# Two gated layers of cross-attention and mixture-of-experts over 64 batches

A Trainium2 kernel in raw Bass, and a series of changes to it. Each change is traced through the code, then its result is given.

The kernel keeps 64 batches of 64 tokens in SBUF as `c.x` and passes them through `stage_attention0`, `stage_experts0`, `stage_attention1` and `stage_experts1`. Each stage gives every engine its own instruction stream, and ordering between engines comes from counted semaphores: `then_inc` on the producer and `need` or `wait_ge` on the consumer. The stages walk over octets of eight batches, and in the first three an octet's head (normalisation, in `stage_experts0` also routing logits) runs one octet ahead of its core. In `stage_experts0` a step `k = o * CH + ch` handles a pair of experts: `gate_up` fills the PSUM banks `G` and `U`, `gelu` and `hidden` build `hid`, `down` fills `DN`, `expert_out` copies it with a bias to `eo`, and `combine` accumulates `OUT` over the octet's eight steps. `finish` then adds `OUT` to the residual, while `M0` and `M1` carry the dispatch and combine weights of the coming steps.

## The kernel

This version passes the check below. Parts that the changes do not touch are left out, as marked.

~~~python
from contextlib import ExitStack
import concourse.bass as bass
from concourse import mybir
F32 = mybir.dt.float32
F32R = mybir.dt.float32r
U8 = mybir.dt.uint8
U32 = mybir.dt.uint32
ALU = mybir.AluOpType
ACT = mybir.ActivationFunctionType
AX = mybir.AxisListType
P = 128
BATCHES = 64
SEQ = 64
D = 128
PAIRS = BATCHES // 2
OB = 8
OP = OB // 2
OT = OB * SEQ
OCTETS = BATCHES // OB
EPS = 1e-5
RMS_EPS = 1e-8
MASKED = -1e30
def need(eng, sem, count):
    if isinstance(count, int) and count <= 0:
        return
    eng.wait_ge(sem, count)
def walk(eng, body):
# ... lines 28 to 33 left out
    body(OCTETS - 1, 1)
def has_core(o):
    return not (isinstance(o, int) and o < 0)
def has_head(o):
    return not (isinstance(o, int) and o >= OCTETS - 1)
def column(vector):
    return vector.rearrange("(d a) -> d a", a=1)
def all_rows(vector):
    return vector.partition_broadcast(P)
def over(ap, n, at):
    ap = ap.unsqueeze(at)
    shape = list(ap.shape)
    shape[at] = n
    return ap.to_broadcast(shape)
class Chip:
    def __init__(self, nc, ins, out, keep):
# ... lines 50 to 59 left out
        self.stored = keep.enter_context(nc.semaphore("out_stored"))
    def sb(self, ctx):
        def make(name, shape, dt=F32):
            return ctx.enter_context(self.nc.sbuf_tensor(name, shape, dt))
        return make
    def bank(self, ctx, name, shape=None, banks=1):
        shape = shape or [P, 512 * banks]
        return ctx.enter_context(self.nc.psum_tensor(name, shape, F32))
    def sem(self, ctx):
# ... lines 69 to 72 left out
        def make(name):
            sems.append(self.nc.alloc_semaphore(name=name))
            return sems[-1]
        ctx.callback(clear)
        return make
def product3(pe, out, stationary, moving, start=True, stop=True, **more):
    pe.matmul(out, stationary[0], moving[0], start=start, stop=False, **more)
    pe.matmul(out, stationary[0], moving[1], start=False, stop=False, **more)
    return pe.matmul(out, stationary[1], moving[0], start=False, stop=stop, **more)
# ... lines 82 to 92 left out
        def _(sp):
            for q in range(4):
                s = slice(q * PAIRS // 4, (q + 1) * PAIRS // 4)
                sp.dma_start(c.x[:, s, :], tokens(ins["x"])[:, s, :]).then_inc(loaded[q], 16)
            for g in range(4):
                src = ins["g_ffn" if g % 2 else "g_xattn"][g // 2:g // 2 + 1]
                sp.dma_start(graw[:, g:g + 1], src.partition_broadcast(P)).then_inc(gate_loaded, 16)
        @block.gpsimd
        def _(pool):
            pool.memset(c.ident[:], 0.0).then_inc(zeroed, 1)
            pool.wait_ge(zeroed, 1)
            pool.affine_select(out=c.ident[:], in_=c.ident[:], compare_op=ALU.not_equal, fill=1.0, base=0,
                               pattern=[[-1, P]], channel_multiplier=1)
        @block.scalar
        def _(act):
            act.wait_ge(gate_loaded, 64)
            act.activation(c.gates[:], graw[:], ACT.Tanh)
        @block.vector
        def _(dve):
            for t in range(PAIRS):
                if t % (PAIRS // 4) == 0:
                    dve.wait_ge(loaded[t // (PAIRS // 4)], 16)
                dve.bn_stats(c.bn[:, t, :], c.x[:, t, :])
def stage_attention0(c):
    nc, ins = c.nc, c.ins
    HEADS, DH = 2, 64
    with ExitStack() as ctx:
# ... lines 120 to 125 left out
        cols = sb("norm_cols0", [P, 4])
        gam = sb("qk_gamma0", [P, 2])
        gam_raw = sb("q_gamma_raw0", [P, 1])
        bout = sb("b_out0", [P, D])
        gbout = sb("gated_b_out0", [P, D])
        mask_raw = sb("mask_raw", [1, BATCHES * SEQ], U8)
        bias = sb("mask_bias", [1, BATCHES * SEQ])
        ones = sb("ones_row0", [1, P])
        xh, ch = sb("x_hat0", [P, OP, D]), sb("ctx_hat0", [P, OP, D])
        kvin = sb("kv_in0", [P, OB, P])
        lat = sb("latents0", [P, OP, P])
        kv = [sb(f"kv0_{i}", [P, OB, 2 * D]) for i in range(2)]
        q = sb("q0", [P, OP, D])
        sq_k, sq_q = sb("sq_k", [P, OB, D]), sb("sq_q", [P, OP, D])
# ... lines 140 to 150 left out
        X, K = c.bank(ctx, "psX", [P, OB, P], 2), c.bank(ctx, "psK", [P, OB // 2, 2 * D], 2)
        S, T = c.bank(ctx, "psS", [P, OB, P], 2), c.bank(ctx, "psT", [P, OB, P], 2)
# ... lines 153 to 158 left out
        block = ctx.enter_context(nc.Block())
        def half_of(g):
            return slice(g * OB // 2, (g + 1) * OB // 2)
        @block.sync
        def _(sp):
            for n in range(4):
                r = slice(n * PAIRS // 4, (n + 1) * PAIRS // 4)
                sp.dma_start(ctx_sb[:, r, :], tokens(ins["ctx_1024"])[:, r, :]).then_inc(ctx_loaded[n], 16)
            for n, name in enumerate(("ln_x_g", "ln_x_b", "ln_l_g", "ln_l_b")):
                sp.dma_start(cols[:, n:n + 1], column(ins["L0_xattn_" + name])).then_inc(s["cols_loaded"], 16)
            for h in range(HEADS):
                r = slice(h * DH, (h + 1) * DH)
                sp.dma_start(gam_raw[r, :], column(ins["L0_xattn_q_gamma"])).then_inc(s["cols_loaded"], 16)
                sp.dma_start(gam[r, 1:2], column(ins["L0_xattn_k_gamma"])).then_inc(s["cols_loaded"], 16)
            sp.dma_start(bout[:], all_rows(ins["L0_xattn_b_out"])).then_inc(s["cols_loaded"], 16)
            sp.dma_start(w_q[:], ins["L0_xattn_W_q"]).then_inc(s["wq_loaded"], 16)
            sp.dma_start(w_kv[:], ins["L0_xattn_W_kv"]).then_inc(s["wq_loaded"], 16)
            sp.dma_start(w_out[:], ins["L0_xattn_W_out"]).then_inc(s["wq_loaded"], 16)
            sp.dma_start(mask_raw[:], ins["mask_BxS2_bk0"].rearrange("(a b) k -> a (b k)", a=1)
                         ).then_inc(s["mask_loaded"], 16)
        @block.gpsimd
        def _(pool):
            pool.memset(ones[:], 1.0).then_inc(s["ones_ready"], 1)
            for i in range(2):
                pool.memset(qT[i][:], 0.0).then_inc(s["zeroed"], 1)
            pool.wait_ge(s["cols_loaded"], 16 * 9)
            pool.tensor_scalar(gam[:, 0:1], gam_raw[:], float(DH) ** -0.5, None, ALU.mult).then_inc(s["gam_ready"], 1)
            pool.tensor_scalar(gbout[:], bout[:], c.gates[:, 0:1], None, ALU.mult).then_inc(s["gbout_ready"], 1)
            pool.wait_ge(s["mask_loaded"], 16)
            pool.tensor_copy(bias[:], mask_raw[:]).then_inc(s["bias_a"], 1)
            pool.wait_ge(s["bias_a"], 1)
            pool.tensor_scalar(bias[:], bias[:], -MASKED, MASKED, ALU.mult, ALU.add).then_inc(s["mask_ready"], 1)
            pool.wait_ge(s["gbout_ready"], 1)
            def body(o, par):
                if has_core(o):
                    for g in range(2):
                        need(pool, s["row_inv"], 2 * o + g + 1)
                        r = half_of(g)
                        pool.tensor_tensor(pr[:, r, :], pr[:, r, :], over(rs[:, r], P, 2), ALU.mult
                                           ).then_inc(s["probs_normed"], 1)
                if has_core(o):
                    need(pool, s["x_hat"], o + 1)
                    xo = c.x[:, bass.ds(4 * o, OP), :]
                    pool.tensor_tensor(xo, xo, over(gbout[:], OP, 1), ALU.add).then_inc(s["x_biased"], 1)
            walk(pool, body)
        @block.vector
        def _(dve):
# ... lines 206 to 218 left out
            dve.wait_ge(s["inv_done"], 2)
            def finish(o):
                need(dve, s["out_proj"], o + 1)
                need(dve, s["x_biased"], o + 1)
                xo = c.x[:, bass.ds(4 * o, OP), :]
                dve.scalar_tensor_tensor(fresh[:], T[:, 0:OP, :], c.gates[:, 0:1], xo, ALU.mult, ALU.add
                                         ).then_inc(s["x_new"], 1)
                keep_fresh(c, dve, o, fresh, bn, s["x_new"], s["bn"])
            def body(o, par):
# ... lines 228 to 242 left out
                if has_core(o):
                    need(dve, s["pt"], o)
                    for g in range(2):
                        r = half_of(g)
                        need(dve, s["sim"], 2 * o + g + 1)
                        dve.tensor_reduce(nmax[:, r], S[:, r, :], AX.X, ALU.max, negate=True).then_inc(s["neg_max"], 1)
                        need(dve, s["neg_max"], 2 * o + g + 1)
                        dve.tensor_tensor(pr[:, r, :], S[:, r, :], over(nmax[:, r], P, 2), ALU.add
                                          ).then_inc(s["shifted"], 1)
                    for g in range(2):
                        r = half_of(g)
                        need(dve, s["exped"], 2 * o + g + 1)
                        dve.tensor_reduce(rs[:, r], pr[:, r, :], AX.X, ALU.add).then_inc(s["row_sum"], 1)
                        need(dve, s["row_sum"], 2 * o + g + 1)
                        dve.reciprocal(rs[:, r], rs[:, r]).then_inc(s["row_inv"], 1)
                if has_head(o):
# ... lines 259 to 271 left out
                    need(dve, s["root"], h + 1)
                    dve.tensor_scalar(root[:], root[:], RMS_EPS, None, ALU.max).then_inc(s["root_max"], 1)
                    need(dve, s["root_max"], h + 1)
                    dve.reciprocal(root[:], root[:]).then_inc(s["root_inv"], 1)
# ... lines 276 to 282 left out
                    dve.tensor_tensor(qn[:].rearrange("p b (h d) -> p (b h) d", h=HEADS),
                                      q[:].rearrange("p b (h d) -> p (b h) d", h=HEADS),
                                      over(root[:, 16:24], DH, 2), ALU.mult).then_inc(s["qn"], 1)
            walk(dve, body)
            finish(OCTETS - 1)
        @block.scalar
        def _(act):
# ... lines 290 to 295 left out
            def body(o, par):
                h = o + 1
                if has_head(o):
# ... lines 299 to 301 left out
                    act.activation(kvin[:, :, SEQ:P], X[:, OP:OB, :].rearrange("p t (b n) -> p (t b) n", b=2),
                                   ACT.Identity, bias=cols[:, 3:4], scale=cols[:, 2:3]).then_inc(s["kv_in"], 1)
                    act.activation(lat[:], X[:, OP:OB, :], ACT.Identity, bias=cols[:, 3:4], scale=cols[:, 2:3]
                                   ).then_inc(s["kv_in"], 1)
                    act.activation(kvin[:, :, 0:SEQ], X[:, 0:OP, :].rearrange("p t (b n) -> p (t b) n", b=2),
                                   ACT.Identity, bias=cols[:, 1:2], scale=cols[:, 0:1]).then_inc(s["kv_in"], 1)
                if has_core(o):
                    for g in range(2):
# ... lines 310 to 325 left out
                if has_core(o):
                    need(act, s["pt"], o + 1)
                    need(act, s["av"], o)
                    for g in range(2):
                        act.copy(pT[:, half_of(g), :], T[:, half_of(g), :]).then_inc(s["probsT"], 1)
                if has_head(o):
                    need(act, s["sum_sq"], 3 * h + 3)
# ... lines 333 to 335 left out
                if has_core(o):
                    need(act, s["av"], o + 1)
                    need(act, s["out_proj"], o)
                    act.copy(oT[0:DH, :, :], S[0:DH, :, 0:SEQ])
                    act.copy(oT[DH:P, :, :], S[DH:P, :, SEQ:P]).then_inc(s["oT_ready"], 1)
                if has_head(o):
                    need(act, s["kt"], h + 1)
                    need(act, s["sim"], 2 * (h - 1))
                    act.activation(kT[1 - par][:], X[:], ACT.Identity, scale=gam[:, 1:2]).then_inc(s["kT_ready"], 1)
                    need(act, s["qt"], h + 1)
                    for hd in range(HEADS):
# ... lines 347 to 354 left out
        def _(pe):
            pe.wait_ge(s["wq_loaded"], 48)
            def body(o, par):
# ... lines 358 to 365 left out
                        last = pe.transpose(X[:, OP + p, :], xh[:, p, :], c.ident[:])
                    last.then_inc(s["tx"], 1)
                if has_core(o):
                    need(pe, s["kT_ready"], o + 1)
                    need(pe, s["qT_ready"], o + 1)
                    if isinstance(o, int) and o == 0:
                        pe.wait_ge(s["ones_ready"], 1)
                        pe.wait_ge(s["mask_ready"], 1)
                    need(pe, s["oT_ready"], o)
                    for b in range(OB):
                        pe.matmul(S[:, b, :], qT[par][:, b, :], kT[par][:, b, :], start=True, stop=False)
                        last = pe.matmul(S[:, b, 0:SEQ], ones[:], bias[0:1, bass.ds((8 * o + b) * SEQ, SEQ)],
                                         start=False, stop=True)
                        if b % (OB // 2) == OB // 2 - 1:
                            last.then_inc(s["sim"], 1)
                if has_head(o):
                    need(pe, s["kv_in"], 3 * h + 3)
                    need(pe, s["qT_ready"], h)
                    for b in range(OB // 2):
                        last = pe.matmul(K[:, b, :], kvin[:, b, :], w_kv[:], start=True, stop=True)
                    last.then_inc(s["kv_proj"], 1)
# ... lines 387 to 423 left out
def stage_experts0(c):
    nc, ins = c.nc, c.ins
    E, F = 16, 2 * P
    CH = E // 2
    EH = 2 * E
    LAST = CH * OCTETS - 1
    with ExitStack() as ctx:
# ... lines 431 to 448 left out
        dn = sb("dispatch", [P, OP, P])
        ct = [sb(f"combineT{i}", [P, OP, P]) for i in range(2)]
        sl = [[sb(f"slots_{n}{i}", [P, 2, OB, SEQ], F32R) for n in ("hi", "lo")] for i in range(2)]
        gel = [sb(f"gelu{i}", [P, OT]) for i in range(2)]
        hid = [sb(f"hidden{i}", [P, 2, OT]) for i in range(2)]
        eo = [sb(f"expert_out{i}", [P, OP, D]) for i in range(2)]
        fresh, bn = sb("x_fresh1", [P, OP, D]), sb("bn_b", [P, OP, 6])
        G = [c.bank(ctx, f"psG{i}") for i in range(2)]
        U = [c.bank(ctx, f"psU{i}") for i in range(2)]
        OUT, DN = c.bank(ctx, "psOut", [P, OP, D]), c.bank(ctx, "psDown", [P, OP, D])
        M = c.bank(ctx, "psM", [P, 2, 512], 2)
        M0 = M[:, 0, :]
        M1 = M[:, 1, :].rearrange("p (t s) -> p t s", t=OP)
# ... lines 462 to 475 left out
        wu_raw = ca[1][:].rearrange("p t n -> p (t n)").rearrange("p (e f) -> p e f", e=E)
        def exists(o, ch, ahead):
            return not isinstance(o, int) or 0 <= CH * o + ch + ahead <= LAST
        @block.sync
        def _(sp):
            sp.dma_start(se_raw, ins["L0_ffn_slot_embeds"].rearrange("e s d -> (e s) d")
                         .rearrange("(c p) d -> p c d", p=P)).then_inc(s["slots_loaded"], 16)
            for n, name in enumerate(("slot_g", "slot_b")):
                sp.dma_start(slot_cols[:, n:n + 1], column(ins["L0_ffn_" + name])).then_inc(s["vecs_loaded"], 16)
            sp.dma_start(slot_cols[:, 2:3], all_rows(ins["L0_ffn_scale"])).then_inc(s["vecs_loaded"], 16)
            sp.dma_start(ng[:], all_rows(ins["L0_ffn_norm_g"])).then_inc(s["vecs_loaded"], 16)
            sp.dma_start(nb[:], all_rows(ins["L0_ffn_norm_b"])).then_inc(s["vecs_loaded"], 16)
            for n, name in enumerate(("bg", "bu")):
                sp.dma_start(b_rows[:, n, :], ins["L0_ffn_" + name].rearrange("e (h f) -> (e h) f", h=2)
                             ).then_inc(s["rows_loaded"], 16)
            sp.dma_start(wg_raw, ins["L0_ffn_Wg"].rearrange("e d f -> d e f")).then_inc(s["wg_loaded"], 16)
            sp.dma_start(wu_raw, ins["L0_ffn_Wu"].rearrange("e d f -> d e f")).then_inc(s["wu_loaded"], 16)
            sp.dma_start(wd[:], ins["L0_ffn_Wd"].rearrange("e (h f) o -> f e h o", h=2)).then_inc(s["wd_loaded"], 16)
            for e in range(2):
                sp.dma_start(bd[e * SEQ:(e + 1) * SEQ, :, :],
                             ins["L0_ffn_bd"].rearrange("(c e) d -> e c d", e=2)[e].partition_broadcast(SEQ)
                             ).then_inc(s["wd_loaded"], 16)
        @block.gpsimd
        def _(pool):
            pool.wait_ge(s["vecs_loaded"], 16 * 5)
            pool.tensor_scalar(slot_gb[:], slot_cols[:, 0:2], slot_cols[:, 2:3], None, ALU.mult
                               ).then_inc(s["slot_gb"], 1)
            def body(o, par):
                for ch in range(CH):
                    k = o * CH + ch
                    if ch == 0 and has_head(o):
                        need(pool, s["x_hat"], o + 2)
                        need(pool, s["sl"], 8 * o)
                        need(pool, s["tx"], o)
                        t = xn[1 - par]
                        pool.tensor_tensor(t[:], xh[:], over(ng[:], OP, 1), ALU.mult).then_inc(s["x_scaled"], 1)
                        need(pool, s["x_scaled"], o + 2)
                        pool.tensor_tensor(t[:], t[:], over(nb[:], OP, 1), ALU.add).then_inc(s["x_normed"], 1)
                    if exists(o, ch, 2):
                        need(pool, s["lb_inv"], k + 3)
                        e = eb[ch % 2]
                        pool.tensor_tensor(e[:], e[:], over(rb[:], SEQ, 2), ALU.mult).then_inc(s["eb_normed"], 1)
            walk(pool, body)
        @block.vector
        def _(dve):
# ... lines 521 to 545 left out
            dve.wait_ge(s["wd_loaded"], 48)
            def hidden(k, e, ch, half):
                q = 4 * k + 2 * e + half
                need(dve, s["up"], q + 1)
                need(dve, s["gelu"], q + 1)
                need(dve, s["down"], 2 * k)
                dve.scalar_tensor_tensor(hid[e][:, half, :], U[half][:], bcol[:, 1, 4 * ch + 2 * e + half:][:, 0:1],
                                         gel[half][:], ALU.add, ALU.mult).then_inc(s["hidden"], 1)
            def expert_out(k, g, ch):
                need(dve, s["down"], 2 * k + g + 1)
                need(dve, s["combined"], 2 * k + g - 1)
                dve.tensor_tensor(eo[g][:], DN[:], over(bd[:, ch, :], OP, 1), ALU.add
                                  ).then_inc(s["eo_ready"], 1)
            def finish(o, par):
                need(dve, s["combined"], 2 * CH * (o + 1))
                need(dve, s["x_normed"], o + 1)
                for p in range(OP):
                    last = dve.scalar_tensor_tensor(fresh[:, p, :], OUT[:, p, :], ra[par][:, p:p + 1],
                                                    c.x[:, 4 * o + p, :], ALU.mult, ALU.add)
                last.then_inc(s["x_new"], 1)
                keep_fresh(c, dve, o, fresh, bn, s["x_new"], s["bn"])
            def body(o, par):
                for ch in range(CH):
                    k = o * CH + ch
                    if has_core(o):
                        hidden(k, 0, ch, 0)
                        if exists(o, ch, -1):
                            expert_out(k - 1, 1, (ch - 1) % CH)
                    if exists(o, ch, 2):
                        e = eb[ch % 2]
                        need(dve, s["lb"], k + 3)
                        scores = M0.rearrange("p (b n) -> p b n", b=OB)
                        dve.tensor_reduce(nm[:], scores, AX.X, ALU.max, negate=True).then_inc(s["lb_max"], 1)
                        need(dve, s["lb_max"], k + 3)
                        need(dve, s["td"], k + 1)
                        dve.tensor_tensor(e[:], scores, over(nm[:], SEQ, 2), ALU.add).then_inc(s["lb_shifted"], 1)
                    if has_core(o):
                        hidden(k, 0, ch, 1)
                        if ch == 0 and not (isinstance(o, int) and o == 0):
                            finish(o - 1, 1 - par)
                    if ch == 0 and has_head(o):
                        need(dve, s["x_normed"], o + 1)
                        for p in range(OP):
                            t = 4 * (o + 1) + p
                            last = dve.tensor_scalar(xh[:, p, :], c.x[:, t, :], c.stats[:, t, 0:1],
                                                     c.inv[:, bass.ds(t, 1)], ALU.subtract, ALU.mult)
                        last.then_inc(s["x_hat"], 1)
                    if has_core(o):
                        hidden(k, 1, ch, 0)
                        hidden(k, 1, ch, 1)
                    if exists(o, ch, 1):
                        i = (ch + 1) % 2
                        need(dve, s["sl_hi"], k + 2)
                        need(dve, s["up"], 4 * k)
                        for b in range(2):
                            hi, lo = (sl[i][n][:].rearrange("p e (t b) n -> p e t b n", b=2)[:, :, :, b, :] for n in (0, 1))
                            last = dve.tensor_tensor(
                                lo, M[:, b, :].rearrange("p (t e n) -> p e t n", t=OP, e=2), hi.bitcast(F32), ALU.subtract)
                        last.then_inc(s["sl_lo"], 1)
                    if has_core(o):
                        expert_out(k, 0, ch)
                    if ch == 1 and has_head(o):
                        need(dve, s["lnT_hi"], o + 2)
                        need(dve, s["la"], 4 * o)
                        need(dve, s["lb"], 8 * o)
                        t = lnT[1 - par]
                        dve.tensor_tensor(t[1][:], M0, t[0][:].bitcast(F32), ALU.subtract).then_inc(s["lnT_lo"], 1)
                    if 2 <= ch < 2 + OP and has_head(o):
                        p = ch - 2
# ... lines 615 to 624 left out
                    if exists(o, ch, 2):
                        e = eb[ch % 2]
                        need(dve, s["lb_exp"], k + 3)
                        need(dve, s["eb_normed"], k + 2)
                        dve.tensor_reduce(rb[:], e[:], AX.X, ALU.add).then_inc(s["lb_sum"], 1)
                        need(dve, s["lb_sum"], k + 3)
                        dve.reciprocal(rb[:], rb[:]).then_inc(s["lb_inv"], 1)
            walk(dve, body)
            expert_out(LAST, 1, CH - 1)
            finish(OCTETS - 1, 1)
        @block.scalar
        def _(act):
            for n, wide in enumerate((PAIRS, CH)):
                act.wait_ge(s["inv_a"], n + 1)
                act.activation(work[:, n, 0:wide], work[:, n, 0:wide], ACT.Sqrt).then_inc(s["inv_b"], 1)
# ... lines 640 to 650 left out
            act.wait_ge(s["split_lo"], 2)
            def gelu(k, e, ch, half):
                q = 4 * k + 2 * e + half
                need(act, s["gate"], q + 1)
                need(act, s["hidden"], q - 1)
                act.activation(gel[half][:], G[half][:], ACT.Gelu, bias=bcol[:, 0, 4 * ch + 2 * e + half:][:, 0:1]
                               ).then_inc(s["gelu"], 1)
            def body(o, par):
                for ch in range(CH):
                    k = o * CH + ch
                    i = (ch + 1) % 2
                    if has_core(o):
                        gelu(k, 0, ch, 0)
                        gelu(k, 0, ch, 1)
                    if exists(o, ch, 1):
                        need(act, s["td"], k + 2)
                        need(act, s["sl"], k + 1)
                        act.copy(dn[:], M1).then_inc(s["d_ready"], 1)
                    if has_core(o):
                        gelu(k, 1, ch, 0)
                    if exists(o, ch, 1):
                        need(act, s["ct_t"], k + 2)
                        need(act, s["combined"], 2 * k)
                        act.copy(ct[i][:], M1).then_inc(s["ct_ready"], 1)
                    if has_core(o):
                        gelu(k, 1, ch, 1)
                    if exists(o, ch, 1):
                        need(act, s["sl"], k + 2)
                        need(act, s["up"], 4 * k)
                        need(act, s["sl_lo"], k)
                        for b in range(2):
                            hi = sl[i][0][:].rearrange("p e (t b) n -> p e t b n", b=2)[:, :, :, b, :]
                            last = act.copy(hi, M[:, b, :].rearrange("p (t e n) -> p e t n", t=OP, e=2))
                        last.then_inc(s["sl_hi"], 1)
                    if ch == 1 and has_head(o):
                        need(act, s["tx"], o + 2)
                        need(act, s["la"], 4 * o)
                        need(act, s["lb"], 8 * o)
                        act.copy(lnT[1 - par][0][:], M0).then_inc(s["lnT_hi"], 1)
                    if exists(o, ch, 2):
                        need(act, s["lb_shifted"], k + 3)
                        act.activation(eb[ch % 2][:], eb[ch % 2][:], ACT.Exp).then_inc(s["lb_exp"], 1)
                    if 2 <= ch < 2 + OP and has_head(o):
                        p = ch - 2
# ... lines 695 to 697 left out
                        act.activation(ca[1 - par][:, p, :], M[:].rearrange("p a n -> p (a n)"), ACT.Exp,
                                       bias=na[:, p:p + 1], accum_out=ra[1 - par][:, p:p + 1]).then_inc(s["la_exp"], 1)
            walk(act, body)
        @block.tensor
        def _(pe):
# ... lines 703 to 713 left out
            pe.wait_ge(s["wd_loaded"], 48)
            def gate_up(k, e, ch, half):
                q = 4 * k + 2 * e + half
                need(pe, s["sl_hi"], k + 1)
                need(pe, s["sl_lo"], k + 1)
                x = [sl[ch % 2][n][:, e, :, :].rearrange("p b n -> p (b n)") for n in (0, 1)]
                cols = slice(half * P, (half + 1) * P)
                need(pe, s["gelu"], q - 1)
                product3(pe, G[half][:], [w[:, 2 * ch + e, cols] for w in wg], x).then_inc(s["gate"], 1)
                need(pe, s["hidden"], q - 1)
                product3(pe, U[half][:], [w[:, 2 * ch + e, cols] for w in wu], x).then_inc(s["up"], 1)
            def down(k, g, ch):
                need(pe, s["hidden"], 4 * k + 4)
                need(pe, s["eo_ready"], 2 * k + g)
                for j in range(OP):
                    b = OP * g + j
                    for half in range(2):
                        for e in range(2):
                            last = pe.matmul(DN[e * SEQ:(e + 1) * SEQ, j, :], hid[e][:, half, b * SEQ:(b + 1) * SEQ],
                                             wd[:, 2 * ch + e, half, :], start=(half == 0), stop=(half == 1))
                last.then_inc(s["down"], 1)
            def combine(k, g, ch, o=None):
                need(pe, s["eo_ready"], 2 * k + g + 1)
                if g == 0:
                    need(pe, s["ct_ready"], k + 1)
                first = ch == 0 and g == 0
                if first:
                    need(pe, s["x_new"], o)
                for j in range(OP):
                    t, r = 2 * g + j // 2, slice(j % 2 * SEQ, (j % 2 + 1) * SEQ)
                    last = pe.matmul(OUT[r, t, :], ct[ch % 2][:, t, r], eo[g][:, j, :], start=first and j < 2,
                                     stop=(ch == CH - 1), skip_group_check=True)
                last.then_inc(s["combined"], 1)
            def body(o, par):
                for ch in range(CH):
                    k = o * CH + ch
                    i = (ch + 1) % 2
                    if has_core(o):
                        gate_up(k, 0, ch, 0)
                        if exists(o, ch, -1):
                            down(k - 1, 1, (ch - 1) % CH)
                            combine(k - 1, 0, (ch - 1) % CH, o)
                    if exists(o, ch, 2):
                        need(pe, s["sl_hi"], k + 1)
                        need(pe, s["sl_lo"], k + 1)
                        if ch == 2 and has_head(o):
                            need(pe, s["lnT_hi"], o + 2)
                            need(pe, s["lnT_lo"], o + 2)
                        if 3 <= ch <= 6 and has_head(o):
                            need(pe, s["la_exp"], 4 * (o + 1) + ch - 2)
                        need(pe, s["lb_shifted"], k + 2)
                        c2 = (ch + 2) % CH
                        ln = lnT[par if ch < CH - 2 else 1 - par]
                        product3(pe, M0, [w[:, c2 * P:(c2 + 1) * P] for w in seT], [w[:] for w in ln]
                                 ).then_inc(s["lb"], 1)
                    if has_core(o):
                        gate_up(k, 0, ch, 1)
                    if exists(o, ch, 1):
                        need(pe, s["eb_normed"], k + 2)
                        need(pe, s["sl_hi"], k + 1)
                        need(pe, s["sl_lo"], k + 1)
                        e = eb[i][:].rearrange("p (t b) n -> p t (b n)", b=2)
                        for t in range(OP):
                            last = pe.transpose(M1[:, t, :], e[:, t, :], c.ident[:])
                        last.then_inc(s["td"], 1)
                    if has_core(o):
                        if exists(o, ch, -1):
                            combine(k - 1, 1, (ch - 1) % CH)
                        gate_up(k, 1, ch, 0)
                    if exists(o, ch, 1):
                        need(pe, s["d_ready"], k + 2)
                        src = ca[par if ch < CH - 1 else 1 - par]
                        c1 = (ch + 1) % CH
                        if c1 == 0:
                            need(pe, s["la_exp"], 4 * (o + 2))
                        for t in range(OP):
                            last = pe.transpose(M1[:, t, :], src[:, t, c1 * P:(c1 + 1) * P], c.ident[:])
                        last.then_inc(s["ct_t"], 1)
                    if has_core(o):
                        gate_up(k, 1, ch, 1)
                    if exists(o, ch, 1):
                        need(pe, s["ct_ready"], k + 2)
                        if exists(o, ch, 2):
                            need(pe, s["lb_shifted"], k + 3)
                        src = xn[par if ch < CH - 1 else 1 - par]
                        for b in range(OB):
                            r = slice((b % 2) * SEQ, (b % 2 + 1) * SEQ)
                            last = pe.matmul(M[:, b % 2, (b // 2) * P:(b // 2 + 1) * P], src[r, b // 2, :],
                                             dn[r, b // 2, :], start=True, stop=True)
                        last.then_inc(s["sl"], 1)
                    if has_core(o):
                        down(k, 0, ch)
                    if ch == 1 and has_head(o):
                        need(pe, s["x_normed"], o + 2)
                        need(pe, s["sl_hi"], k + 2)
                        need(pe, s["sl_lo"], k + 2)
                        for t in range(OP):
                            last = pe.transpose(M[:, 0, t * P:(t + 1) * P], xn[1 - par][:, t, :], c.ident[:])
# ... lines 812 to 818 left out
                        need(pe, s["la_exp"], 4 * (o + 1) + p)
                        for half in range(2):
                            last = product3(pe, M[:, half, :], [w[:, p * P:(p + 1) * P] for w in lnT[1 - par]],
                                            [w[:, half * 512:(half + 1) * 512] for w in seT])
                        last.then_inc(s["la"], 1)
            walk(pe, body)
            down(LAST, 1, CH - 1)
            combine(LAST, 0, CH - 1)
            combine(LAST, 1, CH - 1)
def stage_attention1(c):
    nc, ins = c.nc, c.ins
    H = 8
    HP = H // 2
    SCALE = float(D) ** -0.5
    with ExitStack() as ctx:
# ... lines 834 to 857 left out
        S = [c.bank(ctx, f"psS{i}", [P, HP, P]) for i in range(2)]
        X = c.bank(ctx, "psX2", [P, OB, P], 2)
        Q, T = c.bank(ctx, "psQ"), c.bank(ctx, "psT2", [P, HP, P])
        Y, O = c.bank(ctx, "psY"), c.bank(ctx, "psO2")
        WX = [(X[:, 0:HP, :], X[:, HP:H, :]), (S[0][:], S[1][:]), (T[:], Q[:].rearrange("p (h d) -> p h d", h=HP))]
# ... lines 863 to 868 left out
        block = ctx.enter_context(nc.Block())
        def exists(o, j, back):
            return not isinstance(o, int) or 0 <= OB * o + j - back < BATCHES
        def q_bank(o, h):
# ... lines 873 to 876 left out
            def body(o, par):
                for j in range(OB):
                    slot(o, par, j)
# ... lines 880 to 883 left out
        def _(sp):
            sp.dma_start(b_rows[:, 0, :], ins["L1_xattn_bq"].rearrange("(h d) -> h d", h=H)).then_inc(s["rows_loaded"], 16)
            sp.dma_start(b_rows[:, 1, :], ins["L1_xattn_bkv"][H * D:2 * H * D].rearrange("(h d) -> h d", h=H)
                         ).then_inc(s["rows_loaded"], 16)
            sp.dma_start(wq[:].rearrange("p h d -> p (h d)"), ins["L1_xattn_Wq"]).then_inc(s["w_loaded"], 16)
            sp.dma_start(wkv[:].rearrange("p h d -> p (h d)"), ins["L1_xattn_Wkv"]).then_inc(s["w_loaded"], 16)
            sp.dma_start(wo[:], ins["L1_xattn_Wo"].rearrange("(h k) o -> k h o", k=D)).then_inc(s["o_loaded"], 16)
            sp.dma_start(bo[:], all_rows(ins["L1_xattn_bo"])).then_inc(s["o_loaded"], 16)
            for n, name in enumerate(("gamma_media", "beta_media", "gamma_lat", "beta_lat")):
                sp.dma_start(cols[:, n:n + 1], column(ins["L1_xattn_" + name])).then_inc(s["cols_loaded"], 16)
            for n in range(4):
                r = slice(n * PAIRS // 4, (n + 1) * PAIRS // 4)
                sp.dma_start(ctx_sb[:, r, :], tokens(ins["ctx_1024"])[:, r, :]).then_inc(ctx_loaded[n], 16)
        @block.gpsimd
        def _(pool):
            pool.wait_ge(s["b_ready"], 1)
            pool.tensor_copy(bv_all[:], over(b_cols[:, 1, :], P, 2)).then_inc(s["bv_ready"], 1)
            pool.wait_ge(s["bo_ready"], 1)
            pool.tensor_scalar(gbo[:], bo[:], c.gates[:, 2:3], None, ALU.mult).then_inc(s["gbo_ready"], 1)
            pool.wait_ge(s["gbo_ready"], 1)
            def slot(o, par, j):
                n = o * OB + j
                if exists(o, j, 1):
                    need(pool, s["row_inv"], n)
                    p = pr[(j - 1) % 4]
                    pool.tensor_tensor(p[:], p[:], over(rs[:], P, 2), ALU.mult).then_inc(s["normed"], 1)
                if j == 0 and has_head(o):
                    need(pool, s["x_hat"], o + 2)
                    xo = c.x[:, bass.ds(4 * (o + 1), OP), :]
                    pool.tensor_tensor(xo, xo, over(gbo[:], OP, 1), ALU.add).then_inc(s["x_biased"], 1)
                if j == 1 and has_head(o):
                    need(pool, s["kvT"], 2 * (o + 2))
                    need(pool, s["lat_hi"], o + 2)
                    need(pool, s["q"], 8 * (o + 1))
                    pool.tensor_tensor(lat[1][:], kvT[1 - par][:, :, SEQ:P], lat[0][:].bitcast(F32), ALU.subtract
                                       ).then_inc(s["lat_lo"], 1)
            slots(pool, slot)
        @block.vector
        def _(dve):
# ... lines 923 to 956 left out
            dve.wait_ge(s["bo_prod"], 1)
            dve.tensor_tensor(bo[:], O[:, 0:D], bo[:], ALU.add).then_inc(s["bo_ready"], 1)
            def slot(o, par, j):
                n = o * OB + j
                if j == 0 and has_head(o) and has_core(o):
                    hats(o + 1)
                if exists(o, j, 0):
                    need(dve, s["scores"], n + 1)
                    dve.tensor_reduce(nmax[j % 2][:], S[j % 2][:], AX.X, ALU.max, negate=True).then_inc(s["neg_max"], 1)
                    need(dve, s["neg_max"], n + 1)
                    need(dve, s["tp"], n - 3)
                    dve.tensor_tensor(pr[j % 4][:], S[j % 2][:], over(nmax[j % 2][:], P, 2), ALU.add).then_inc(s["shifted"], 1)
                if exists(o, j, 1):
                    need(dve, s["exped"], n)
                    need(dve, s["normed"], n - 1)
                    dve.tensor_reduce(rs[:], pr[(j - 1) % 4][:], AX.X, ALU.add).then_inc(s["row_sum"], 1)
                    need(dve, s["row_sum"], n)
                    dve.reciprocal(rs[:], rs[:]).then_inc(s["row_inv"], 1)
                if j % 2 == 1 and exists(o, j, 5):
# ... lines 976 to 981 left out
                    need(dve, s["x_new"], t + 1)
                    dve.bn_stats(bn[:], fresh[:]).then_inc(s["bn"], 1)
                    dve.tensor_scalar(c.x[:, t, :], fresh[:], 1.0, None, ALU.mult)
                    need(dve, s["bn"], t + 1)
# ... lines 986 to 988 left out
        def _(act):
# ... lines 990 to 995 left out
            def q_out(o, par, h):
                Q = q_bank(o, h)
# ... lines 998 to 1036 left out
        def _(pe):
# ... lines 1038 to 1068 left out
            def q_in(o, par, h):
                Q = q_bank(o, h)
# ... lines 1071 to 1125 left out
def stage_experts1(c):
    nc, ins = c.nc, c.ins
    E, HALVES = 8, 2
    WB = E * HALVES // OP
    TAKEN = -3e38
    with ExitStack() as ctx:
# ... lines 1132 to 1149 left out
        G = [c.bank(ctx, f"psG3_{i}") for i in range(2)]
        U = [c.bank(ctx, f"psU3_{i}") for i in range(2)]
        Y = [c.bank(ctx, f"psY3_{i}", [P, OP, D]) for i in range(2)]
        TX = [c.bank(ctx, f"psTX3_{i}") for i in range(2)]
        LT = Y[1][0:E].rearrange("p a b -> p (a b)")
        WX = [G[0], U[0], G[1], U[1]]
        L = Y[0][:].rearrange("p a b -> p (a b)")[:, 0:PAIRS * E].rearrange("p (t e) -> p t e", e=E)
# ... lines 1157 to 1166 left out
        def _(sp):
            sp.dma_start(r_raw[:], ins["L1_ffn_router_w"]).then_inc(s["router_loaded"], 16)
            for n, name in enumerate(("w_gate", "w_up")):
                sp.dma_start(raw[n][:], ins["L1_ffn_" + name].rearrange("e (h f) d -> f (e h) d", h=HALVES)
                             ).then_inc(w_loaded[n], 16)
            sp.dma_start(raw[2][:].rearrange("o (e h) f -> o e (h f)", h=HALVES),
                         ins["L1_ffn_w_down"].rearrange("e o f -> o e f")).then_inc(w_loaded[2], 16)
            def body(o):
                need(sp, s["added"], E * (o + 1))
                sp.dma_start(tokens(c.out)[:, bass.ds(4 * o, OP), :], c.x[:, bass.ds(4 * o, OP), :]
                             ).then_inc(c.stored, 16)
            octets(sp, body)
            sp.wait_ge(c.stored, 16 * OCTETS)
        @block.gpsimd
        def _(pool):
            for e in range(E):
                pool.memset(order[:, e:e + 1], float(E - e)).then_inc(s["order_ready"], 1)
# ... lines 1184 to 1301 left out
            def body(o):
                for e in range(E):
                    q = 2 * (E * o + e)
                    for half in range(HALVES):
                        need(act, s["gate"], q + half + 1)
                        need(act, s["hidden"], q + half - 1)
                        act.activation(act_[half][:], G[half][:], ACT.Silu).then_inc(s["silu"], 1)
# ... lines 1309 to 1353 left out
            def down(o, e):
                q = E * o + e
                need(pe, s["hidden"], 2 * (q + 1))
                if isinstance(o, int) and q < 2:
                    pe.wait_ge(s["copied"], 1)
                need(pe, s["added"], q - 1)
                for t in range(OP):
                    for half in range(HALVES):
                        last = pe.matmul(Y[e % 2][:, t, :], hid[e % 2][:, half, t * P:(t + 1) * P],
                                         wd[:, HALVES * e + half, :], start=(half == 0), stop=(half == 1))
                last.then_inc(s["down"], 1)
# ... lines 1365 to 1401 left out
def kernel(**inputs):
# ... lines 1403 to 1407 left out
    for name, value in inputs.items():
        a = np.ascontiguousarray(value)
        arrays[f"in_{name}"] = a
        ins[name] = nc.dram_tensor(f"in_{name}", a.shape, mybir.dt.from_np(a.dtype), kind="ExternalInput").ap()
    out = nc.dram_tensor("out", (BATCHES, SEQ, D), F32, kind="ExternalOutput").ap()
# ... lines 1413 to 1416 left out
~~~

## The check

Each version is built for the chip and then run in the instruction-level simulator with its race detector on. The run must end, and the outputs must be finite and agree with the reference within bounds. A version can fail by a data race (a PSUM bank conflict among them), a semaphore race, a deadlock, NaN or inf, wrong values, a read of memory that it has not written, or a refusal by the build. The simulator fills memory that was never written with NaN and refuses most reads of bytes that still belong to an earlier tile.

## Change 1, to the kernel above

~~~diff
--- before.py
+++ after.py
@@ -579,10 +579,6 @@
                         need(dve, s["lb_max"], k + 3)
                         need(dve, s["td"], k + 1)
                         dve.tensor_tensor(e[:], scores, over(nm[:], SEQ, 2), ALU.add).then_inc(s["lb_shifted"], 1)
-                    if has_core(o):
-                        hidden(k, 0, ch, 1)
-                        if ch == 0 and not (isinstance(o, int) and o == 0):
-                            finish(o - 1, 1 - par)
                     if ch == 0 and has_head(o):
                         need(dve, s["x_normed"], o + 1)
                         for p in range(OP):
@@ -591,6 +587,9 @@
                                                      c.inv[:, bass.ds(t, 1)], ALU.subtract, ALU.mult)
                         last.then_inc(s["x_hat"], 1)
                     if has_core(o):
+                        hidden(k, 0, ch, 1)
+                        if ch == 0 and not (isinstance(o, int) and o == 0):
+                            finish(o - 1, 1 - par)
                         hidden(k, 1, ch, 0)
                         hidden(k, 1, ch, 1)
                     if exists(o, ch, 1):
~~~

On the vector engine of `stage_experts0`, the change moves `hidden(k, 0, ch, 1)` and the `finish(o - 1, 1 - par)` behind it from before the block that writes `xh` to after it. Two things are to be checked: whether the block's wait on `x_normed` can be met without the `hidden` and `x_new` increments now behind it, and whether `finish` and that block touch different tiles of `c.x`.

The block waits with `need(dve, s["x_normed"], o + 1)`. Pool raises that count in octet o - 1, after waiting for `x_hat` o + 1, `sl` 8 * (o - 1) and `tx` o - 1. The first comes from the vector engine in octet o - 1. The second comes from tensor step k = 8o - 10, in octet o - 2. The scalar engine already waited for the third in octet o - 3. None needs `hidden(k, 0, ch, 1)` or an `x_new` of octet o, so the wait is met. Behind it, `finish(o - 1, 1 - par)` waits for `combined` 16o, whose `combine(k - 1, 1)` needs `eo_ready` 2k, raised above the block; the `gate_up` before it needs no `hidden` count beyond 4k. The four `hidden` calls keep their order, so every count keeps its meaning.

`finish(o - 1)` reads `c.x` tiles 4o - 4 to 4o - 1 and hands octet o - 1 to `keep_fresh`. The block reads tiles 4o + 4 to 4o + 7, with `c.stats` and `c.inv` at the same indices. The outputs printed are the separate buffers `x_fresh1` and `xh`, and `keep_fresh` is given octet o - 1 alone, so swapping the two crosses no shared bytes.

Verdict: it passes the check.

Result: the version passed the check.

## Change 2, to the kernel above

~~~diff
--- before.py
+++ after.py
@@ -129,8 +129,8 @@
         bout = sb("b_out0", [P, D])
         gbout = sb("gated_b_out0", [P, D])
         mask_raw = sb("mask_raw", [1, BATCHES * SEQ], U8)
-        bias = sb("mask_bias", [1, BATCHES * SEQ])
-        ones = sb("ones_row0", [1, P])
+        bias = sb("mask_bias", [P, BATCHES * SEQ], F32R)
+        ones = sb("ones_row0", [P, P], F32R)
         xh, ch = sb("x_hat0", [P, OP, D]), sb("ctx_hat0", [P, OP, D])
         kvin = sb("kv_in0", [P, OB, P])
         lat = sb("latents0", [P, OP, P])
@@ -178,16 +178,18 @@
                          ).then_inc(s["mask_loaded"], 16)
         @block.gpsimd
         def _(pool):
-            pool.memset(ones[:], 1.0).then_inc(s["ones_ready"], 1)
+            pool.memset(ones[:].bitcast(F32), 0.0).then_inc(s["ones_ready"], 1)
+            pool.memset(bias[:].bitcast(F32), 0.0).then_inc(s["ones_ready"], 1)
+            pool.wait_ge(s["ones_ready"], 2)
+            pool.memset(ones[0:1, :].bitcast(F32), 1.0).then_inc(s["ones_ready"], 1)
             for i in range(2):
                 pool.memset(qT[i][:], 0.0).then_inc(s["zeroed"], 1)
             pool.wait_ge(s["cols_loaded"], 16 * 9)
             pool.tensor_scalar(gam[:, 0:1], gam_raw[:], float(DH) ** -0.5, None, ALU.mult).then_inc(s["gam_ready"], 1)
             pool.tensor_scalar(gbout[:], bout[:], c.gates[:, 0:1], None, ALU.mult).then_inc(s["gbout_ready"], 1)
             pool.wait_ge(s["mask_loaded"], 16)
-            pool.tensor_copy(bias[:], mask_raw[:]).then_inc(s["bias_a"], 1)
-            pool.wait_ge(s["bias_a"], 1)
-            pool.tensor_scalar(bias[:], bias[:], -MASKED, MASKED, ALU.mult, ALU.add).then_inc(s["mask_ready"], 1)
+            pool.tensor_scalar(bias[0:1, :], mask_raw[:], -MASKED, MASKED, ALU.mult, ALU.add
+                               ).then_inc(s["mask_ready"], 1)
             pool.wait_ge(s["gbout_ready"], 1)
             def body(o, par):
                 if has_core(o):
@@ -369,15 +371,16 @@
                     need(pe, s["kT_ready"], o + 1)
                     need(pe, s["qT_ready"], o + 1)
                     if isinstance(o, int) and o == 0:
-                        pe.wait_ge(s["ones_ready"], 1)
+                        pe.wait_ge(s["ones_ready"], 3)
                         pe.wait_ge(s["mask_ready"], 1)
                     need(pe, s["oT_ready"], o)
-                    for b in range(OB):
-                        pe.matmul(S[:, b, :], qT[par][:, b, :], kT[par][:, b, :], start=True, stop=False)
-                        last = pe.matmul(S[:, b, 0:SEQ], ones[:], bias[0:1, bass.ds((8 * o + b) * SEQ, SEQ)],
-                                         start=False, stop=True)
-                        if b % (OB // 2) == OB // 2 - 1:
-                            last.then_inc(s["sim"], 1)
+                    for g in range(2):
+                        pe.matmul(S[:, half_of(g), 0:SEQ], ones[:], bias[:, bass.ds((8 * o + 4 * g) * SEQ, OB // 2 * SEQ)],
+                                  start=True, stop=False, skip_group_check=True)
+                        for b in range(g * OB // 2, (g + 1) * OB // 2):
+                            last = pe.matmul(S[:, b, :], qT[par][:, b, :], kT[par][:, b, :], start=False,
+                                             stop=True, skip_group_check=True)
+                        last.then_inc(s["sim"], 1)
                 if has_head(o):
                     need(pe, s["kv_in"], 3 * h + 3)
                     need(pe, s["qT_ready"], h)
@@ -591,7 +594,9 @@
                                                      c.inv[:, bass.ds(t, 1)], ALU.subtract, ALU.mult)
                         last.then_inc(s["x_hat"], 1)
                     if has_core(o):
+                        hidden(k, 0, ch, 1)
                         hidden(k, 1, ch, 0)
+                        expert_out(k, 0, ch)
                         hidden(k, 1, ch, 1)
                     if exists(o, ch, 1):
                         i = (ch + 1) % 2
@@ -603,7 +608,7 @@
                                 lo, M[:, b, :].rearrange("p (t e n) -> p e t n", t=OP, e=2), hi.bitcast(F32), ALU.subtract)
                         last.then_inc(s["sl_lo"], 1)
                     if has_core(o):
-                        expert_out(k, 0, ch)
+                        expert_out(k, 1, ch)
                     if ch == 1 and has_head(o):
                         need(dve, s["lnT_hi"], o + 2)
                         need(dve, s["la"], 4 * o)
@@ -630,7 +635,6 @@
                         need(dve, s["lb_sum"], k + 3)
                         dve.reciprocal(rb[:], rb[:]).then_inc(s["lb_inv"], 1)
             walk(dve, body)
-            expert_out(LAST, 1, CH - 1)
             finish(OCTETS - 1, 1)
         @block.scalar
         def _(act):
@@ -723,14 +727,15 @@
                 need(pe, s["hidden"], q - 1)
                 product3(pe, U[half][:], [w[:, 2 * ch + e, cols] for w in wu], x).then_inc(s["up"], 1)
             def down(k, g, ch):
-                need(pe, s["hidden"], 4 * k + 4)
                 need(pe, s["eo_ready"], 2 * k + g)
-                for j in range(OP):
-                    b = OP * g + j
-                    for half in range(2):
+                for half in range(2):
+                    need(pe, s["hidden"], 4 * k + 3 + half)
+                    for j in range(OP):
+                        b = OP * g + j
                         for e in range(2):
                             last = pe.matmul(DN[e * SEQ:(e + 1) * SEQ, j, :], hid[e][:, half, b * SEQ:(b + 1) * SEQ],
-                                             wd[:, 2 * ch + e, half, :], start=(half == 0), stop=(half == 1))
+                                             wd[:, 2 * ch + e, half, :], start=(half == 0 and j == 0), stop=(half == 1),
+                                             skip_group_check=True)
                 last.then_inc(s["down"], 1)
             def combine(k, g, ch, o=None):
                 need(pe, s["eo_ready"], 2 * k + g + 1)
~~~

The change widens `bias` and `ones` to 128 partitions, issues the mask matmul first, runs `down` half by half, and adds `hidden` and `expert_out` calls in the vector loop, dropping the tail one. Two things are to be checked: whether the mask matmul's `start=True` leaves `S` ready for every score matmul, and whether each `hidden` and `eo_ready` count stands for the write that `down` and `combine` need.

`S[:, half_of(g), :]` is 4 × 128 fp32, one 2 KiB bank. The mask matmul writes 4 × 64 of its columns on 128 partitions. By the Trainium skill's PSUM page, `start=True` clears the whole bank's written bits on those quadrants and sets them on the columns addressed. The scores, with `start=False`, therefore add in `0:SEQ` and overwrite elsewhere. This place holds.

The vector loop still has its `hidden(k, 0, ch, 1)` ahead of `finish`, and the change adds the same call before `hidden(k, 1, ch, 0)`. Both have q = 4k + 1 and wait for `up` 4k + 2, `gelu` 4k + 2 and `down` 2k, so the first call's waits already satisfy the second's. Both write `hid[0][:, 1, :]`, and nothing between them waits for the first one's increment. From k = 0 that is two unordered writes of `hidden0`.

On the chip, count 4k + 2 also lets `gel[1]` and `U[1]` be refilled under the second call. Further, at k = 0 `hidden` 4 now precedes `hidden(0, 1, 0, 1)`, so `down` may read early; that lies behind the duplicate. The version has a data race.

Verdict: it fails with a data race.

Result: the version failed with a data race.

~~~text
RaceCondition: Single-core race (core 0)
WRITE(hidden0) without proper synchronization with prior op WRITE(hidden0) which is DVE instruction #485, but this WRITE is only synchronized with DVE instructions through #483.
Prior Instruction I-1808 : DVE TensorScalarPtr wait:S[b_gelu]>=2 out=[dt.float32@hidden0_set+512:[[1024, 128], [1, 512]]] in=[dt.float32@psU1_set:[[512, 128], [1, 512]], dt.float32@b_cols_set+33:[[64, 128], [1, 1]], dt.float32@gelu1_set:[[512, 128], [1, 512]]] op0=AluOpType.add reverse0=False op1=AluOpType.mult reverse1=False apply_transpose=False is_tensor_scalar_addr=False is_scalar_tensor_tensor=True is_tensor_tensor_scan=False negate_second_output=False  update:S[b_hidden]++1
[cut]
~~~

## Change 3, to the kernel above

~~~diff
--- before.py
+++ after.py
@@ -129,8 +129,8 @@
         bout = sb("b_out0", [P, D])
         gbout = sb("gated_b_out0", [P, D])
         mask_raw = sb("mask_raw", [1, BATCHES * SEQ], U8)
-        bias = sb("mask_bias", [1, BATCHES * SEQ])
-        ones = sb("ones_row0", [1, P])
+        bias = sb("mask_bias", [P, BATCHES * SEQ], F32R)
+        ones = sb("ones_row0", [P, P], F32R)
         xh, ch = sb("x_hat0", [P, OP, D]), sb("ctx_hat0", [P, OP, D])
         kvin = sb("kv_in0", [P, OB, P])
         lat = sb("latents0", [P, OP, P])
@@ -178,16 +178,18 @@
                          ).then_inc(s["mask_loaded"], 16)
         @block.gpsimd
         def _(pool):
-            pool.memset(ones[:], 1.0).then_inc(s["ones_ready"], 1)
+            pool.memset(ones[:].bitcast(F32), 0.0).then_inc(s["ones_ready"], 1)
+            pool.memset(bias[:].bitcast(F32), 0.0).then_inc(s["ones_ready"], 1)
+            pool.wait_ge(s["ones_ready"], 2)
+            pool.memset(ones[0:1, :].bitcast(F32), 1.0).then_inc(s["ones_ready"], 1)
             for i in range(2):
                 pool.memset(qT[i][:], 0.0).then_inc(s["zeroed"], 1)
             pool.wait_ge(s["cols_loaded"], 16 * 9)
             pool.tensor_scalar(gam[:, 0:1], gam_raw[:], float(DH) ** -0.5, None, ALU.mult).then_inc(s["gam_ready"], 1)
             pool.tensor_scalar(gbout[:], bout[:], c.gates[:, 0:1], None, ALU.mult).then_inc(s["gbout_ready"], 1)
             pool.wait_ge(s["mask_loaded"], 16)
-            pool.tensor_copy(bias[:], mask_raw[:]).then_inc(s["bias_a"], 1)
-            pool.wait_ge(s["bias_a"], 1)
-            pool.tensor_scalar(bias[:], bias[:], -MASKED, MASKED, ALU.mult, ALU.add).then_inc(s["mask_ready"], 1)
+            pool.tensor_scalar(bias[0:1, :], mask_raw[:], -MASKED, MASKED, ALU.mult, ALU.add
+                               ).then_inc(s["mask_ready"], 1)
             pool.wait_ge(s["gbout_ready"], 1)
             def body(o, par):
                 if has_core(o):
@@ -369,15 +371,16 @@
                     need(pe, s["kT_ready"], o + 1)
                     need(pe, s["qT_ready"], o + 1)
                     if isinstance(o, int) and o == 0:
-                        pe.wait_ge(s["ones_ready"], 1)
+                        pe.wait_ge(s["ones_ready"], 3)
                         pe.wait_ge(s["mask_ready"], 1)
                     need(pe, s["oT_ready"], o)
-                    for b in range(OB):
-                        pe.matmul(S[:, b, :], qT[par][:, b, :], kT[par][:, b, :], start=True, stop=False)
-                        last = pe.matmul(S[:, b, 0:SEQ], ones[:], bias[0:1, bass.ds((8 * o + b) * SEQ, SEQ)],
-                                         start=False, stop=True)
-                        if b % (OB // 2) == OB // 2 - 1:
-                            last.then_inc(s["sim"], 1)
+                    for g in range(2):
+                        pe.matmul(S[:, half_of(g), 0:SEQ], ones[:], bias[:, bass.ds((8 * o + 4 * g) * SEQ, OB // 2 * SEQ)],
+                                  start=True, stop=False, skip_group_check=True)
+                        for b in range(g * OB // 2, (g + 1) * OB // 2):
+                            last = pe.matmul(S[:, b, :], qT[par][:, b, :], kT[par][:, b, :], start=False,
+                                             stop=True, skip_group_check=True)
+                        last.then_inc(s["sim"], 1)
                 if has_head(o):
                     need(pe, s["kv_in"], 3 * h + 3)
                     need(pe, s["qT_ready"], h)
@@ -723,14 +726,15 @@
                 need(pe, s["hidden"], q - 1)
                 product3(pe, U[half][:], [w[:, 2 * ch + e, cols] for w in wu], x).then_inc(s["up"], 1)
             def down(k, g, ch):
-                need(pe, s["hidden"], 4 * k + 4)
                 need(pe, s["eo_ready"], 2 * k + g)
-                for j in range(OP):
-                    b = OP * g + j
-                    for half in range(2):
+                for half in range(2):
+                    need(pe, s["hidden"], 4 * k + 3 + half)
+                    for j in range(OP):
+                        b = OP * g + j
                         for e in range(2):
                             last = pe.matmul(DN[e * SEQ:(e + 1) * SEQ, j, :], hid[e][:, half, b * SEQ:(b + 1) * SEQ],
-                                             wd[:, 2 * ch + e, half, :], start=(half == 0), stop=(half == 1))
+                                             wd[:, 2 * ch + e, half, :], start=(half == 0 and j == 0), stop=(half == 1),
+                                             skip_group_check=True)
                 last.then_inc(s["down"], 1)
             def combine(k, g, ch, o=None):
                 need(pe, s["eo_ready"], 2 * k + g + 1)
~~~

The change widens `bias` and `ones` to 128 partitions in `F32R`, issues one mask matmul per half of `S` before the scores, and runs `down` half by half with one `start` per `e`. Two things are to be checked: whether the scores add to the mask in columns `0:SEQ` and overwrite elsewhere, and whether `DN`'s start flags and `hidden` counts fit the new order.

`ones` has ones in row 0 and zeros below, and `bias` holds the mask in row 0 over zeros; `ones_ready` 3 and `mask_ready` 1 cover all these writes. Each half of `S` is 512 fp32, one bank. The Trainium skill's PSUM page says a first matmul clears the written bits of the bank on the quadrants written, here all four, and sets them only on the columns it addresses. After the mask matmul the bits stand on `0:SEQ` of four batches. Each score matmul with `start=False` then adds there and overwrites columns `SEQ:P`.

`DN` is also one bank. At `half == 0 and j == 0`, e = 0 clears partitions 0 to 63 and e = 1 clears 64 to 127, which are separate quadrants. The remaining j of half 0 overwrite, and half 1 adds.

`hidden` counts run 4k + 1 to 4k + 4 for (e, half) = (0,0), (0,1), (1,0), (1,1). Half 0 needs the first and third, so 4k + 3 is enough; half 1 waits for 4k + 4. `eo_ready` 2k + g still means the previous `expert_out` has read `DN`.

Verdict: it passes the check.

Result: the version passed the check.

## Change 4, on top of change 3

~~~diff
--- before.py
+++ after.py
@@ -571,21 +571,10 @@
                 for ch in range(CH):
                     k = o * CH + ch
                     if has_core(o):
-                        hidden(k, 0, ch, 0)
                         if exists(o, ch, -1):
                             expert_out(k - 1, 1, (ch - 1) % CH)
-                    if exists(o, ch, 2):
-                        e = eb[ch % 2]
-                        need(dve, s["lb"], k + 3)
-                        scores = M0.rearrange("p (b n) -> p b n", b=OB)
-                        dve.tensor_reduce(nm[:], scores, AX.X, ALU.max, negate=True).then_inc(s["lb_max"], 1)
-                        need(dve, s["lb_max"], k + 3)
-                        need(dve, s["td"], k + 1)
-                        dve.tensor_tensor(e[:], scores, over(nm[:], SEQ, 2), ALU.add).then_inc(s["lb_shifted"], 1)
-                    if has_core(o):
+                        hidden(k, 0, ch, 0)
                         hidden(k, 0, ch, 1)
-                        if ch == 0 and not (isinstance(o, int) and o == 0):
-                            finish(o - 1, 1 - par)
                     if ch == 0 and has_head(o):
                         need(dve, s["x_normed"], o + 1)
                         for p in range(OP):
@@ -596,6 +585,18 @@
                     if has_core(o):
                         hidden(k, 1, ch, 0)
                         hidden(k, 1, ch, 1)
+                    if exists(o, ch, 2):
+                        e = eb[ch % 2]
+                        need(dve, s["lb"], k + 3)
+                        scores = M0.rearrange("p (b n) -> p b n", b=OB)
+                        dve.tensor_reduce(nm[:], scores, AX.X, ALU.max, negate=True).then_inc(s["lb_max"], 1)
+                        need(dve, s["lb_max"], k + 3)
+                        need(dve, s["td"], k + 1)
+                        dve.tensor_tensor(e[:], scores, over(nm[:], SEQ, 2), ALU.add).then_inc(s["lb_shifted"], 1)
+                    if has_core(o):
+                        expert_out(k, 0, ch)
+                        if ch == 0 and not (isinstance(o, int) and o == 0):
+                            finish(o - 1, 1 - par)
                     if exists(o, ch, 1):
                         i = (ch + 1) % 2
                         need(dve, s["sl_hi"], k + 2)
@@ -605,8 +606,6 @@
                             last = dve.tensor_tensor(
                                 lo, M[:, b, :].rearrange("p (t e n) -> p e t n", t=OP, e=2), hi.bitcast(F32), ALU.subtract)
                         last.then_inc(s["sl_lo"], 1)
-                    if has_core(o):
-                        expert_out(k, 0, ch)
                     if ch == 1 and has_head(o):
                         need(dve, s["lnT_hi"], o + 2)
                         need(dve, s["la"], 4 * o)
@@ -663,20 +662,17 @@
                     k = o * CH + ch
                     i = (ch + 1) % 2
                     if has_core(o):
-                        gelu(k, 0, ch, 0)
-                        gelu(k, 0, ch, 1)
+                        for e in range(2):
+                            for half in range(2):
+                                gelu(k, e, ch, half)
                     if exists(o, ch, 1):
                         need(act, s["td"], k + 2)
                         need(act, s["sl"], k + 1)
                         act.copy(dn[:], M1).then_inc(s["d_ready"], 1)
-                    if has_core(o):
-                        gelu(k, 1, ch, 0)
                     if exists(o, ch, 1):
                         need(act, s["ct_t"], k + 2)
                         need(act, s["combined"], 2 * k)
                         act.copy(ct[i][:], M1).then_inc(s["ct_ready"], 1)
-                    if has_core(o):
-                        gelu(k, 1, ch, 1)
                     if exists(o, ch, 1):
                         need(act, s["sl"], k + 2)
                         need(act, s["up"], 4 * k)
@@ -753,10 +749,9 @@
                     k = o * CH + ch
                     i = (ch + 1) % 2
                     if has_core(o):
-                        gate_up(k, 0, ch, 0)
-                        if exists(o, ch, -1):
-                            down(k - 1, 1, (ch - 1) % CH)
-                            combine(k - 1, 0, (ch - 1) % CH, o)
+                        for e in range(2):
+                            for half in range(2):
+                                gate_up(k, e, ch, half)
                     if exists(o, ch, 2):
                         need(pe, s["sl_hi"], k + 1)
                         need(pe, s["sl_lo"], k + 1)
@@ -770,8 +765,8 @@
                         ln = lnT[par if ch < CH - 2 else 1 - par]
                         product3(pe, M0, [w[:, c2 * P:(c2 + 1) * P] for w in seT], [w[:] for w in ln]
                                  ).then_inc(s["lb"], 1)
-                    if has_core(o):
-                        gate_up(k, 0, ch, 1)
+                    if has_core(o) and exists(o, ch, -1):
+                        combine(k - 1, 1, (ch - 1) % CH)
                     if exists(o, ch, 1):
                         need(pe, s["eb_normed"], k + 2)
                         need(pe, s["sl_hi"], k + 1)
@@ -781,9 +776,7 @@
                             last = pe.transpose(M1[:, t, :], e[:, t, :], c.ident[:])
                         last.then_inc(s["td"], 1)
                     if has_core(o):
-                        if exists(o, ch, -1):
-                            combine(k - 1, 1, (ch - 1) % CH)
-                        gate_up(k, 1, ch, 0)
+                        down(k, 0, ch)
                     if exists(o, ch, 1):
                         need(pe, s["d_ready"], k + 2)
                         src = ca[par if ch < CH - 1 else 1 - par]
@@ -794,7 +787,7 @@
                             last = pe.transpose(M1[:, t, :], src[:, t, c1 * P:(c1 + 1) * P], c.ident[:])
                         last.then_inc(s["ct_t"], 1)
                     if has_core(o):
-                        gate_up(k, 1, ch, 1)
+                        down(k, 1, ch)
                     if exists(o, ch, 1):
                         need(pe, s["ct_ready"], k + 2)
                         if exists(o, ch, 2):
@@ -806,7 +799,7 @@
                                              dn[r, b // 2, :], start=True, stop=True)
                         last.then_inc(s["sl"], 1)
                     if has_core(o):
-                        down(k, 0, ch)
+                        combine(k, 0, ch, o)
                     if ch == 1 and has_head(o):
                         need(pe, s["x_normed"], o + 2)
                         need(pe, s["sl_hi"], k + 2)
@@ -826,8 +819,6 @@
                                             [w[:, half * 512:(half + 1) * 512] for w in seT])
                         last.then_inc(s["la"], 1)
             walk(pe, body)
-            down(LAST, 1, CH - 1)
-            combine(LAST, 0, CH - 1)
             combine(LAST, 1, CH - 1)
 def stage_attention1(c):
     nc, ins = c.nc, c.ins
~~~

The change reorders `stage_experts0`: four `gate_up` and four `gelu` calls run together, `down(k, 1)` and `combine(k, 0)` join `down(k, 0)` in step `k`, and the vector loop follows. Two things are to be checked: whether `down(k, 1)` waits on an `eo_ready` that the vector engine reaches without later tensor work, and whether `finish` has read `OUT` before the next octet's first `combine` writes it.

`down(k, 1)` waits for `eo_ready` 2k + 1, raised by `expert_out(k, 0)`. That call needs `down` 2k + 1, from `down(k, 0)` earlier in the tensor queue, and `combined` 2k - 1, from the previous step. Ahead of it in the vector queue, `expert_out(k - 1, 1)` needs `down` 2k, the four `hidden` calls need `up` through 4k + 4, and the `eb` block needs `lb` k + 3 and `td` k + 1. The tensor engine issues the four `gate_up` calls and then `lb` before either `down`, and `td` k + 1 belongs to step k - 1. The `gate_up` waits need no `hidden` count beyond 4k + 2, which the vector engine writes before it waits for `lb`. No wait points to later tensor work.

`finish(o - 1)` runs in step k = 8o after `combined` 16o, raised by `combine(k - 1, 1)`, ahead of that step's `down(k, 0)`. Its `x_new` increment sits on the last of four instructions reading `OUT`. `combine(k, 0, ch, o)` at `ch == 0` waits for `x_new` o, exactly that increment, before its `start=True`. `OUT` is therefore read before it is overwritten.

Verdict: it passes the check.

Result: the version passed the check.

## Change 5, on top of change 4

~~~diff
--- before.py
+++ after.py
@@ -571,10 +571,21 @@
                 for ch in range(CH):
                     k = o * CH + ch
                     if has_core(o):
+                        hidden(k, 0, ch, 0)
                         if exists(o, ch, -1):
                             expert_out(k - 1, 1, (ch - 1) % CH)
-                        hidden(k, 0, ch, 0)
+                    if exists(o, ch, 2):
+                        e = eb[ch % 2]
+                        need(dve, s["lb"], k + 3)
+                        scores = M0.rearrange("p (b n) -> p b n", b=OB)
+                        dve.tensor_reduce(nm[:], scores, AX.X, ALU.max, negate=True).then_inc(s["lb_max"], 1)
+                        need(dve, s["lb_max"], k + 3)
+                        need(dve, s["td"], k + 1)
+                        dve.tensor_tensor(e[:], scores, over(nm[:], SEQ, 2), ALU.add).then_inc(s["lb_shifted"], 1)
+                    if has_core(o):
                         hidden(k, 0, ch, 1)
+                        if ch == 0 and not (isinstance(o, int) and o == 0):
+                            finish(o - 1, 1 - par)
                     if ch == 0 and has_head(o):
                         need(dve, s["x_normed"], o + 1)
                         for p in range(OP):
@@ -606,6 +617,8 @@
                             last = dve.tensor_tensor(
                                 lo, M[:, b, :].rearrange("p (t e n) -> p e t n", t=OP, e=2), hi.bitcast(F32), ALU.subtract)
                         last.then_inc(s["sl_lo"], 1)
+                    if has_core(o):
+                        expert_out(k, 0, ch)
                     if ch == 1 and has_head(o):
                         need(dve, s["lnT_hi"], o + 2)
                         need(dve, s["la"], 4 * o)
@@ -662,17 +675,20 @@
                     k = o * CH + ch
                     i = (ch + 1) % 2
                     if has_core(o):
-                        for e in range(2):
-                            for half in range(2):
-                                gelu(k, e, ch, half)
+                        gelu(k, 0, ch, 0)
+                        gelu(k, 0, ch, 1)
                     if exists(o, ch, 1):
                         need(act, s["td"], k + 2)
                         need(act, s["sl"], k + 1)
                         act.copy(dn[:], M1).then_inc(s["d_ready"], 1)
+                    if has_core(o):
+                        gelu(k, 1, ch, 0)
                     if exists(o, ch, 1):
                         need(act, s["ct_t"], k + 2)
                         need(act, s["combined"], 2 * k)
                         act.copy(ct[i][:], M1).then_inc(s["ct_ready"], 1)
+                    if has_core(o):
+                        gelu(k, 1, ch, 1)
                     if exists(o, ch, 1):
                         need(act, s["sl"], k + 2)
                         need(act, s["up"], 4 * k)
~~~

The change adds to the vector loop an earlier `eb` block, an earlier `finish` and a later `expert_out(k, 0, ch)`, moves `hidden(k, 0, ch, 0)` up, and spreads the `gelu` calls between copies. Two things are to be checked: whether the tensor engine can raise `lb` without a `hidden` issued behind the vector engine's wait on it, and whether each `lb_shifted` and `eo_ready` count stands for one distinct result.

The tensor queue still issues all four `gate_up` calls before `lb`. At k = 0, `gate_up(0, 1, 0, 1)` has q = 3 and waits for `hidden` 2. The vector engine has issued only `hidden(0, 0, 0, 0)` when it stops at `need(dve, s["lb"], 3)`; `hidden(0, 0, 0, 1)` stands behind that wait. Each queue waits for the other. Steps k = -2 and k = -1 have no core, so execution meets the second place before this circle.

The later `eb` block is not removed, so each step with `exists(o, ch, 2)` runs the block twice. The first such step is o = -1, ch = 6, k = -2, where `has_core(o)` is false and nothing stands between the copies. The first `tensor_tensor` reads `nm` and raises `lb_shifted`. The second `tensor_reduce` writes `nm` after waiting only for `lb` 1, already met. No vector wait covers the first add, so this write races with its read of `nm`.

On the chip the second add also rewrites `eb[0]` while `ACT.Exp`, released by `lb_shifted` 1, may be using it. `expert_out(k, 0, ch)` is doubled too, so `eo_ready` loses its meaning.

Verdict: it fails with a data race.

Result: the version failed with a data race.

~~~text
RaceCondition: Single-core race (core 0)
WRITE(neg_max_d) without proper synchronization with prior op READ(neg_max_d) which is DVE instruction #473, but this WRITE is only synchronized with DVE instructions through #472.
Prior Instruction I-1781 : DVE TensorTensor wait:S[b_lb_max]>=1 out=[dt.float32@dispatchT0_set:[[512, 128], [1, 512]]] in=[dt.float32@psM_set:[[1024, 128], [1, 512]], dt.float32@neg_max_d_set:[[8, 128], [1, 8], [0, 64]]] op=AluOpType.add  update:S[b_lb_shifted]++1
Current Instruction I-1783 : DVE TensorReduce wait:S[b_lb]>=1 out=[dt.float32@neg_max_d_set:[[8, 128], [1, 8]]] in=[dt.float32@psM_set:[[1024, 128], [64, 8], [1, 64]]] op=AluOpType.max axis=AxisListType.X negate=True  update:S[b_lb_max]++1
~~~

## Change 6, on top of change 1

~~~diff
--- before.py
+++ after.py
@@ -452,7 +452,7 @@
         gel = [sb(f"gelu{i}", [P, OT]) for i in range(2)]
         hid = [sb(f"hidden{i}", [P, 2, OT]) for i in range(2)]
         eo = [sb(f"expert_out{i}", [P, OP, D]) for i in range(2)]
-        fresh, bn = sb("x_fresh1", [P, OP, D]), sb("bn_b", [P, OP, 6])
+        fresh, bn = xh, sb("bn_b", [P, OP, 6])
         G = [c.bank(ctx, f"psG{i}") for i in range(2)]
         U = [c.bank(ctx, f"psU{i}") for i in range(2)]
         OUT, DN = c.bank(ctx, "psOut", [P, OP, D]), c.bank(ctx, "psDown", [P, OP, D])
~~~

The change drops the buffer `x_fresh1` and makes `fresh` another name for `xh` in `stage_experts0`. Two things are to be checked: whether the pool engine's multiply of `xh` into `xn` has finished before `finish` writes `fresh`, and whether everything that `keep_fresh` reads from `fresh` has been read before the next normalised octet is written to `xh`.

In octet o the vector engine writes `xh` for octet o + 1 and raises `x_hat` to o + 2. Pool's multiply of that data ends before `x_normed` o + 2. `finish(o - 1, 1 - par)`, further down the same queue, waits for `combined` 16o and `x_normed` o only, two counts too low. Its write of `fresh`, now `xh`, can land before Pool has read the normalised octet, so `xn` would be wrong on the chip.

The next normalised octet is written one octet later, behind `x_normed` o + 2 and many vector waits on the engine's own increments, such as `lb_max`. That side is closed. The octet just written is not.

The four `xh` writes are followed by `hidden(k, 0, ch, 1)` and then by `finish` writing the same `[:, p, :]` bytes. The waits between, on `up`, `gelu`, `down`, `combined` and `x_normed` o, all rest on vector work issued before those writes, and none of them is a wait for `x_hat`. The Trainium skill's VectorE page says the flush between vector instructions is no data-visibility fence. This pair shares one queue whatever Pool's pace, so it is met in any case: two unordered writes of `xh`, a data race.

Verdict: it fails with a data race.

Result: the version failed with a data race.

~~~text
RaceCondition: Single-core race (core 0)
WRITE(x_hat1) without proper synchronization with prior op WRITE(x_hat1) which is DVE instruction #592, but this WRITE is only synchronized with DVE instructions through #590.
Prior Instruction I-2260 : DVE TensorScalarPtr out=[dt.float32@x_hat1_set:[[512, 128], [1, 128]]] in=[dt.float32@x_set:R[DVE_tmp_2267][[4096, 128], [1, 128]], dt.float32@x_stats_set:R[DVE_tmp_2273][[64, 128], [1, 1]], dt.float32@x_inv_set:R[DVE_tmp_2277][[32, 128], [1, 1]]] op0=AluOpType.subtract reverse0=False op1=AluOpType.mult reverse1=False apply_transpose=False is_tensor_scalar_addr=False is_scalar_tensor_tensor=False is_tensor_tensor_scan=False negate_second_output=False 
[cut]
~~~
